# A change to a kernel

A Trainium2 kernel in raw Bass. Each change is traced through the code before it is run; then its result is given, and at the end why.

## The inputs

From the reference program:

~~~python
kernel_name = 'mk_perceiver_d4_seqx_r4_c9b012'
~~~

The reference program's inputs, by name, type and shape:

~~~text
x: float32 [32, 32, 256]
ctx_768: float32 [32, 257, 192]
L0_xattn_Wq: float32 [256, 256]
L0_xattn_bq: float32 [256]
L0_xattn_Wk: float32 [192, 256]
L0_xattn_bk: float32 [256]
L0_xattn_Wv: float32 [192, 256]
L0_xattn_bv: float32 [256]
L0_xattn_Wo: float32 [256, 256]
L0_xattn_bo: float32 [256]
L0_attn_Wq: float32 [256, 256]
L0_attn_Wk: float32 [256, 256]
L0_attn_Wv: float32 [256, 256]
L0_attn_Wo: float32 [256, 256]
L0_attn_Wqp: float32 [256, 256]
L0_attn_Wkp: float32 [256, 256]
L0_attn_lambda_raw: float32 [16]
L0_ffn_gate_w: float32 [256, 8]
L0_ffn_gate_b: float32 [8]
L0_ffn_w1: float32 [8, 256, 1024]
L0_ffn_b1: float32 [8, 1024]
L0_ffn_w2: float32 [8, 1024, 256]
L0_ffn_b2: float32 [8, 256]
L1_xattn_Wq: float32 [256, 256]
L1_xattn_bq: float32 [256]
L1_xattn_Wk: float32 [192, 256]
L1_xattn_bk: float32 [256]
L1_xattn_Wv: float32 [192, 256]
L1_xattn_bv: float32 [256]
L1_xattn_Wo: float32 [256, 256]
L1_xattn_bo: float32 [256]
L1_attn_w_qkv: float32 [256, 768]
L1_attn_w_out: float32 [256, 256]
L1_attn_b_out: float32 [256]
L1_attn_gamma: float32 [256]
L1_attn_beta: float32 [256]
L1_ffn_gate: float32 [256, 16]
L1_ffn_W1: float32 [16, 256, 512]
L1_ffn_b1: float32 [16, 512]
L1_ffn_W2: float32 [16, 512, 256]
L1_ffn_b2: float32 [16, 256]
L2_xattn_Wq: float32 [256, 512]
L2_xattn_Wk: float32 [192, 512]
L2_xattn_Wv: float32 [192, 512]
L2_xattn_Wo: float32 [512, 256]
L2_xattn_bo: float32 [256]
L2_attn_attention_mask: int32 [4, 512]
L2_attn_ln_attn_g: float32 [256]
L2_attn_ln_attn_b: float32 [256]
L2_attn_Wq: float32 [256, 256]
L2_attn_bq: float32 [256]
L2_attn_Wk: float32 [256, 256]
L2_attn_bk: float32 [256]
L2_attn_Wv: float32 [256, 256]
L2_attn_bv: float32 [256]
L2_attn_ln_conv_g: float32 [256]
L2_attn_ln_conv_b: float32 [256]
L2_attn_conv_w: float32 [256, 64, 4]
L2_attn_conv_b: float32 [256]
L2_attn_ln_boom_g: float32 [256]
L2_attn_ln_boom_b: float32 [256]
L2_attn_Wb: float32 [1024, 256]
L2_attn_bb: float32 [1024]
L2_attn_Wu: float32 [256, 1024]
L2_attn_bu: float32 [256]
L2_ffn_Wr: float32 [256, 8]
L2_ffn_br: float32 [8]
L2_ffn_W1: float32 [8, 256, 256]
L2_ffn_b1: float32 [8, 256]
L2_ffn_W2: float32 [8, 256, 256]
L2_ffn_b2: float32 [8, 256]
L3_xattn_Wq: float32 [256, 256]
L3_xattn_bq: float32 [256]
L3_xattn_Wk: float32 [192, 256]
L3_xattn_bk: float32 [256]
L3_xattn_Wv: float32 [192, 256]
L3_xattn_bv: float32 [256]
L3_attn_Wq: float32 [256, 16, 16]
L3_attn_Wk: float32 [256, 16, 16]
L3_attn_Wv: float32 [256, 16, 16]
L3_attn_Wout: float32 [16, 16, 256]
L3_ffn_qw: float32 [256, 256]
L3_ffn_qb: float32 [256]
L3_ffn_kw: float32 [256, 64]
L3_ffn_kb: float32 [64]
L3_ffn_vw: float32 [256, 64]
L3_ffn_vb: float32 [64]
L3_ffn_ow: float32 [256, 256]
L3_ffn_ob: float32 [256]
L3_ffn_gate_w: float32 [256, 8]
L3_ffn_w1: float32 [8, 256, 512]
L3_ffn_w2: float32 [8, 512, 256]
L3_ffn_norm1_w: float32 [256]
L3_ffn_norm2_w: float32 [256]
~~~

## The kernel

This version passes the check below. Parts that the changes do not touch are left out, as marked.

~~~python
from collections import namedtuple
from contextlib import ExitStack, contextmanager, nullcontext
import numpy as np
import concourse.bass as bass
from concourse import mybir
F32, F32R = mybir.dt.float32, mybir.dt.float32r
ALU = mybir.AluOpType
ACT = mybir.ActivationFunctionType
AX = mybir.AxisListType
ds = bass.ds
P = 128
B, S, D = 32, 32, 256
T = B * S
NT = T // P
BT = P // S
DC = D // P
LK, DK = 257, 192
LP = LK + LK % 2
BANK = 512
LN_EPS = 1e-5
RMS_EPS = 1e-6
NEG = -1.0e30
def most_blocks(n_exp, top):
    return (T * top + n_exp * (P - 1)) // P
def first_result():
    return -(-most_blocks(16, 3) * P // T) * T
def constants():
    p = np.arange(P)
# ... lines 29 to 35 stand in the diff
    out["before"] = (p[:, None] < p[None, :]).astype(f)
    out["ones"] = np.ones((P, P), f)
    out["tail16"] = ((p[:, None] < 4 * BT) & (p[:, None] // 4 == np.arange(BT)[None, :])).astype(f)
    out["tile8"] = (p[:, None] // 8 == np.arange(NT)[None, :]).astype(f)
    out["half2"] = (p[:, None] // 16 % 2 == np.arange(2)[None, :]).astype(f)
    out["quarter4"] = (p[:, None] // 16 % 4 == np.arange(4)[None, :]).astype(f)
    out["tail4"] = ((p[:, None] < 2 * BT) & (p[:, None] % BT == np.arange(BT)[None, :])).astype(f)
    out["down8"] = np.tile(8 - np.arange(8), (P, 1)).astype(f)
    out["down16"] = np.tile(16 - np.arange(16), (P, 1)).astype(f)
    out["steps"] = np.tile((P * np.arange(NT)).astype(f), (P, 1))
    out["firsts"] = np.tile((P * np.arange(most_blocks(16, 3) + 1)).astype(f), (P, 1))
    out["spare"] = (np.arange(most_blocks(16, 3))[None, :] * P + p[:, None] + 1 - first_result()).astype(f)
    out["row"] = np.tile(np.arange(P).astype(f), (P, 1))
    out["targets"] = (1 + np.arange(3 * NT)[None, :] * P + p[:, None]).astype(f)
    out["eps"] = np.tile(np.array([LN_EPS, RMS_EPS, LN_EPS ** 2], f), (P, 1))
    q = np.arange(P)[None, :]
# ... lines 52 to 61 left out
def context_tiles(c):
# ... lines 63 to 65 left out
    rows = c[:, 0:2 * P].reshape(NT, BT, 2, P, DK).transpose(3, 0, 1, 2, 4)
# ... lines 67 to 86 left out
def packs(i):
# ... lines 88 to 103 left out
    lam = np.repeat(g("lambda_raw"), 16)
# ... lines 105 to 123 left out
    def heads(w):
# ... lines 125 to 129 left out
    def moe(gate, bias, b1, b2, tiled=True):
# ... lines 131 to 144 left out
    return (np.stack([chunks(a) for a in w1]), np.stack([chunks(a) for a in w2]))
# ... lines 146 to 151 left out
def stage(k, names):
# ... lines 153 to 157 left out
    k.retired = list(sems.values())
# ... lines 159 to 163 left out
def buffers(k, dtype=F32, **shapes):
    with ExitStack() as ctx:
        k.buffers += 1
        made = {n: ctx.enter_context(k.nc.sbuf_tensor(f"{n}_{k.buffers}", list(s), dtype)) for n, s in shapes.items()}
        yield namedtuple("Buffers", made)(**made)
# ... lines 169 to 176 left out
FAR = ("ctx_turned", "ctx_rows", "ctx_tails")
# ... lines 178 to 182 left out
    views, at = {}, 0
# ... lines 184 to 194 left out
    return Weights(at=(k.weights_loaded[i % 2], 16 * (i // 2 + 1)), **views)
def place(k, name, wanted):
    at = 0
# ... lines 198 to 205 left out
def spread(ap, n, axis):
    shape = list(ap.shape)
    return ap.unsqueeze(axis).broadcast_to(shape[:axis] + [n] + shape[axis:])
# ... lines 209 to 231 left out
def load_early(k, sp, s, early, ahead=()):
    for dst, src, done in ahead:
        sp.dma_start(dst, src).then_inc(done, 16)
    for dst, src in early:
        sp.dma_start(dst, src).then_inc(s.early_loaded, 16)
    fetch_weights(k, sp)
    if early:
        sp.wait_ge(s.early_loaded, 16 * len(early))
def clear_diagonal(k, v, vx, cleared):
# ... lines 241 to 253 stand in the diff
    HT = NT // 2
    HI, LO = 0, 1
    TERMS = ((HI, HI), (HI, LO), (LO, HI))
    ws = [w for _, w, _, _ in jobs] + [w for _, w, _ in token_major]
    starts = [sum(w.shape[2] for w in ws[:n]) for n in range(len(ws) + 1)]
    units = [("channel", n, dst, bias, scale, m) for n, (dst, w, bias, scale) in enumerate(jobs)
             for m in range(w.shape[2] // P)]
    units += [("token", len(jobs) + n, dst, r_, None, q) for n, (dst, w, r_) in enumerate(token_major) for q in range(2)]
    owner = ["act" if n % 2 == 0 and (u[3] is None or (u[0] == "channel" and u[4] == 1.0)) else "dve"
             for n, u in enumerate(units)]
    total = {e: owner.count(e) for e in ("act", "dve")}
# ... lines 265 to 271 stand in the diff
            r = ctx.enter_context(buffers(k, F32R, x=[P, 2, DC, T], w=[P, 2, DC, starts[-1]]))
        if logits is not None:
            l = ctx.enter_context(buffers(k, logits=[logits.shape[2], T]))
        if ws and gain is not None:
            f = ctx.enter_context(buffers(k, x=[P, DC, T]))
        def turned_tiles(half, c):
# ... lines 278 to 280 left out
            return padded[:, c, half * 16:(half + 1) * 16, :], bank.rearrange("p (b s) -> p b s", s=S)
        def taken(n, half):
            return (s.taken_act if owner[n] == "act" else s.taken_dve, half * total[owner[n]] + rank[n] + 1)
# ... lines 284 to 288 left out
            tile = half * HT + 2 * at
            return dst[:, tile:tile + 2, :, 0:16], bank.rearrange("p (t h d) -> p t h d", t=2, d=16)
        @block.sync
        def _(sp):
            load_early(k, sp, s, early, ahead)
            if diagonal is not None:
# ... lines 295 to 301 stand in the diff
                for t in range(HT):
                    pe.wait_ge(s.norm_done, half * HT + t + 1)
                    for c in range(DC):
                        mm = nc.tensor.transpose(k.ps[:, 2 * half + c, t * P:(t + 1) * P],
                                                 z[:, half * HT + t, c * P:(c + 1) * P], k.ident)
                mm.then_inc(s.turned, 1)
# ... lines 308 to 333 left out
            if fold:
                first, second, bias = fold[0:3]
# ... lines 336 to 346 left out
                mm.then_inc(s.folded, 1)
# ... lines 348 to 358 left out
            if logits is not None:
                E = logits.shape[2]
# ... lines 361 to 372 left out
        def _(act):
            def round_weights(n):
                nc.scalar.copy(r.w[:, HI, :, starts[n]:starts[n + 1]], ws[n]).then_inc(s.w_hi, 1)
            def deviation(half):
                tiles = slice(half * HT, (half + 1) * HT)
                if known and half == 1:
                    return
                if known:
                    tiles = slice(0, NT)
                else:
                    act.wait_ge(s.aggr_done, (half + 1) * HT)
                if not once:
                    nc.scalar.activation(b.std[:, tiles], k.mv[:, tiles, 1], ACT.Sqrt, bias=k.eps[:, 0:1]).then_inc(s.std_done, 1)
                else:
                    nc.scalar.activation(b.std[:, tiles], k.mv[:, tiles, 1], ACT.Sqrt, bias=k.eps[:, 2:3],
                                         scale=1.0 + LN_EPS).then_inc(s.std_done, 1)
                    nc.scalar.activation(b.std1[:, tiles], k.mv[:, tiles, 1], ACT.Sqrt, bias=k.eps[:, 0:1]).then_inc(s.first_std, 1)
            def take_turned(half):
                tokens = slice(half * 512, (half + 1) * 512)
                act.wait_ge(s.turned, half + 1)
                for c in range(DC):
                    if ws and gain is None:
                        nc.scalar.copy(r.x[:, HI, c, tokens], k.ps[:, 2 * half + c, :]).then_inc(s.x_hi, 1)
                    elif ws:
                        nc.scalar.activation(f.x[:, c, tokens], k.ps[:, 2 * half + c, :], ACT.Identity,
                                             bias=shift[:, c:c + 1], scale=gain[:, c:c + 1]).then_inc(s.x_gained, 1)
# ... lines 399 to 404 left out
            def take_product(half, n):
                kind, _, _, bias, scale, m = units[n]
# ... lines 407 to 430 left out
            if fold:
                product, offset, scale = fold[3:6]
# ... lines 433 to 448 left out
            if logits is not None:
                for half in range(2):
                    tokens = slice(half * 512, (half + 1) * 512)
# ... lines 452 to 578 left out
def cross_attention(k, w, qt, given, clamp=None):
    nc = k.nc
    KB, VB, OB, SB, TB = 0, 2, 3, 4, 0
    TAIL, ONE = 2 * P, 16
# ... lines 583 to 945 left out
def absorbed_attention(k, w, qt, given, rows):
    nc = k.nc
    HD, NH, NG = 64, 8, 2
# ... lines 949 to 954 left out
    with stage(k, names) as (block, s), \
# ... lines 956 to 1079 left out
        def _(act):
            def exponentials(n, par):
                act.wait_ge(s.max_ready, n + 1)
                for g in range(NG):
                    last = nc.scalar.activation(b.p[:, par, g, :], k.ps[:, SB + g, 0:LK], ACT.Exp,
                                                bias=b.nmax[:, par, g:g + 1], accum_out=b.sums[:, par, g:g + 1])
# ... lines 1086 to 1089 left out
            def take_weighted(n, par):
                act.wait_ge(s.u_done, n + 1)
                act.wait_ge(s.rsum_ready, n + 1)
                for g in range(NG):
                    last = nc.scalar.activation(b.u[:, par, g, 0:DK], k.ps[:, UB, g * 256:g * 256 + DK], ACT.Copy,
                                                scale=b.rsum[:, par, g:g + 1])
# ... lines 1096 to 1159 left out
        def _(dve):
# ... lines 1161 to 1172 left out
            def reciprocals(n, par):
                dve.wait_ge(s.probs_ready, n + 1)
                nc.vector.reciprocal(b.rsum[:, par, :], b.sums[:, par, :]).then_inc(s.rsum_ready, 1)
# ... lines 1176 to 1248 left out
            add(NT - 1)
            note(NT - 1)
            settle(NT - 1)
def self_attention(k, w, sets, kx, v, vx, into, causal=False, relu=False, scale=0.25, after=None):
    nc = k.nc
    SB, TB, PB, OB, YB = 0, 4, 5, 6, 7
# ... lines 1255 to 1261 stand in the diff
        if i == 0 and m == 2 and e < 2:
            return "dve"
        return ("act", "dve", "pool")[m]
    def spreads(engine, i):
# ... lines 1266 to 1277 stand in the diff
            at = SB + 2 * (i % 2)
            return k.ps[:, at:at + 2, 0:DC * P].rearrange("p r (c h l) -> p r c h l", c=DC, h=4)
# ... lines 1280 to 1286 stand in the diff
                for engine, done in (("act", s.spread_act), ("dve", s.spread_dve), ("pool", s.spread_pool)):
                    if spreads(engine, i):
# ... lines 1289 to 1297 stand in the diff
                        for r in range(2):
                            rows = slice(r * 64, (r + 1) * 64)
                            for b_ in range(BT):
                                own = i * P + b_ * S
                                last = nc.tensor.matmul(k.ps[b_ * S:(b_ + 1) * S, at + r, c * P:(c + 1) * P],
                                                        queries[rows, c, own:own + S],
                                                        kx[rows, i % 2, m, c, :, b_ * S:(b_ + 1) * S],
                                                        start=not causal, stop=m == len(sets) - 1,
                                                        skip_group_check=True)
# ... lines 1307 to 1315 left out
            def probs_values(i):
                if i == 0:
                    pe.wait_ge(k.values_spread[0], first_half)
                if i == 4:
                    pe.wait_ge(k.values_spread[1], second_half)
# ... lines 1321 to 1356 left out
            if after == "turned":
                for half in range(2):
                    for t in range(4):
                        pe.wait_ge(s.z_ready, half * 4 + t + 1)
# ... lines 1361 to 1363 left out
                    last.then_inc(s.z_turned, 1)
        @block.scalar
        def _(act):
# ... lines 1367 to 1372 left out
            def probs(i):
                if relu:
                    act.wait_ge(s.scores_done, i + 1)
                    nc.scalar.activation(b.p[:, i % 2], score_banks(i), ACT.Relu, scale=scale).then_inc(s.probs_ready, 1)
                else:
                    act.wait_ge(s.shifted, i + 1)
                    nc.scalar.activation(b.p[:, i % 2], b.sc[:, i % 2], ACT.Exp, scale=scale).then_inc(s.probs_ready, 1)
# ... lines 1380 to 1383 left out
            for i in range(NT):
                act.wait_ge(s.turned_done, i + 1)
                nc.scalar.copy(b.pt[:].rearrange("p g q -> p (g q)"), k.ps[:, TB, :]).then_inc(s.turned_ready, 1)
                if i > 0:
                    act.wait_ge(s.ot_done, i)
                    nc.scalar.copy(b.ot[:].rearrange("p c q -> p (c q)"), k.ps[:, OB, 0:D]).then_inc(s.ot_ready, 1)
# ... lines 1390 to 1394 left out
            nc.scalar.copy(b.ot[:].rearrange("p c q -> p (c q)"), k.ps[:, OB, 0:D]).then_inc(s.ot_ready, 1)
            nc.scalar.activation(k.warm[:], k.eps[:, 0:1], ACT.Sqrt)
            if after == "added":
                act.wait_ge(s.settled, NT)
                nc.scalar.activation(b.root[:], k.mv[:, :, 1], ACT.Sqrt, bias=k.eps[:, 0:1]).then_inc(s.rooted, 1)
            if after == "turned":
                act.wait_ge(s.noted, NT)
                nc.scalar.activation(b.root[:], k.mv[:, :, 1], ACT.Sqrt, bias=k.eps[:, 1:2]).then_inc(s.rooted, 1)
                for half in range(2):
                    act.wait_ge(s.z_turned, half + 1)
# ... lines 1405 to 1407 left out
        def _(pool):
# ... lines 1409 to 1416 left out
            if w.bo is not None:
                pool.wait_ge(*w.at)
                nc.gpsimd.tensor_tensor(into[:], into[:], spread(w.bo, NT, 1), ALU.add).then_inc(s.y_biased, 1)
# ... lines 1420 to 1422 left out
        def _(dve):
# ... lines 1424 to 1429 left out
            def shift(i):
                if not relu:
# ... lines 1432 to 1436 left out
                    nc.vector.tensor_tensor(b.sc[:, i % 2], score_banks(i), spread(b.m[:, i % 2], S, 4), ALU.subtract).then_inc(s.shifted, 1)
            def normalize_outputs(i):
                dve.wait_ge(s.pv_done, i + 1)
                by_head = k.ps[:, PB, 0:16 * 17].rearrange("p (h d) -> p h d", d=17)
                sums = by_head[:, :, ONE]
                if relu:
                    nc.vector.tensor_scalar(b.sums[:], sums, 1e-6, None, ALU.add).then_inc(s.sums_ready, 1)
                    dve.wait_ge(s.sums_ready, i + 1)
                    sums = b.sums[:]
                nc.vector.reciprocal(b.rsum[:], sums).then_inc(s.rsum_ready, 1)
                dve.wait_ge(s.rsum_ready, i + 1)
                nc.vector.tensor_tensor(b.o[:], by_head[:, :, 0:16], spread(b.rsum[:], 16, 2), ALU.mult).then_inc(s.o_ready, 1)
# ... lines 1449 to 1453 left out
            def note(i):
                dve.wait_ge(s.y_added, i + 1)
                if after == "turned":
                    if i >= 2:
                        dve.wait_ge(s.noted, i - 1)
                    nc.vector.tensor_tensor_reduce(b.square[:, i % 2, :], into[:, i, :], into[:, i, :], 1.0 / D, 0.0, ALU.mult,
# ... lines 1460 to 1463 left out
                nc.vector.bn_aggr(k.mv[:, i, :], k.stats[:, i, :]).then_inc(s.settled, 1)
                if after == "added":
                    dve.wait_ge(s.settled, i + 1)
                    nc.vector.scalar_tensor_tensor(into[:, i, :], into[:, i, :], k.mv[:, i, 0:1], w.gamma, ALU.subtract,
                                                   ALU.mult).then_inc(s.scaled, 1)
            def note_sum(i):
# ... lines 1470 to 1475 stand in the diff
                nc.vector.tensor_tensor(k.x[:], k.x[:], spread(w.beta, NT, 1), ALU.add).then_inc(s.x_shifted, 1)
                dve.wait_ge(s.x_shifted, 1)
            shift(0)
            spread_keys(2)
            for i in range(NT):
                if i + 1 < NT:
# ... lines 1482 to 1492 left out
            if after is not None:
                dve.wait_ge(s.rooted, 1)
                nc.vector.reciprocal(b.inverse[:], b.root[:]).then_inc(s.inverted, 1)
                dve.wait_ge(s.inverted, 1)
            if after == "added":
                for i in range(NT):
                    dve.wait_ge(s.scaled, i + 1)
                    nc.vector.scalar_tensor_tensor(k.x[:, i, :], into[:, i, :], b.inverse[:, i:i + 1], k.x[:, i, :],
                                                   ALU.mult, ALU.add).then_inc(s.x_added, 1)
# ... lines 1502 to 1507 left out
            if after == "turned":
                for i in range(NT):
                    nc.vector.scalar_tensor_tensor(into[:, i, :], into[:, i, :], b.inverse[:, i:i + 1], w.gamma,
                                                   ALU.mult, ALU.mult).then_inc(s.z_ready, 1)
                dve.wait_ge(s.z_turned, 2)
                nc.vector.tensor_copy(k.ht[:, 1, 512:1024], k.ps[:, 3, :])
# ... lines 1514 to 1533 stand in the diff
                dve.wait_ge(s.exp_done, u + 1)
                nc.vector.tensor_scalar(b.f[:, u], amp[:, u], 1.0, None, ALU.add).then_inc(s.plus_done, 1)
                dve.wait_ge(s.plus_done, u + 1)
                nc.vector.scalar_tensor_tensor(amp[:, u], b.f[:, u], -1.0, amp[:, u], ALU.add,
                                               ALU.subtract).then_inc(s.rest_done, 1)
            def amplitude(u):
                dve.wait_ge(s.ln_done, u + 1)
                nc.vector.scalar_tensor_tensor(b.f[:, u], qk[:, u], 0.0, b.f[:, u], ALU.max, ALU.add).then_inc(s.sum_done, 1)
# ... lines 1542 to 1547 stand in the diff
                nc.vector.scalar_tensor_tensor(amp[:, u], qk[:, u], -1.0, qk[:, u], ALU.mult, ALU.max).then_inc(s.abs_done, 1)
            for u in range(2):
                plus(u)
            dve.wait_ge(s.lam_tanh, 1)
            nc.vector.tensor_scalar(b.lam[:, 1], b.lam[:, 0], 0.5, None, ALU.mult).then_inc(s.lam_done, 1)
            for u in range(2):
# ... lines 1554 to 1578 stand in the diff
            for u in range(2):
                act.wait_ge(s.abs_done, u + 1)
# ... lines 1581 to 1629 stand in the diff
    CAP = int(1.25 * T * top / E)
    W = NT * E
    down = k.down8 if E == 8 else k.down16
    mm_name = "step exp_done mask_ready spread_done comb_ready turned"
    with stage(k, mm_name) as (block, s), \
            buffers(k, l=[P, NT, E], r=[P, NT, E], eq=[P, NT, E], pick=[P, NT, E], mask=[P, NT, E], pr=[P, NT, E],
                    m=[P, NT], m1=[P, NT], sm=[P, NT], rs=[P, NT]) as b:
        @block.tensor
        def _(pe):
            if kind in ("sequence", "capacity"):
                pe.wait_ge(s.mask_ready, 1)
                flat = b.mask[:].rearrange("p t e -> p (t e)")
# ... lines 1642 to 1648 left out
                mm.then_inc(s.spread_done, 1)
# ... lines 1650 to 1655 left out
        def _(act):
            if kind != "sequence":
                act.wait_ge(s.step, EXP_AT[kind])
                nc.scalar.activation(b.pr[:], b.pr[:], ACT.Exp,
                                     scale=-1.0 if kind == "capacity" else 1.0).then_inc(s.exp_done, 1)
# ... lines 1661 to 1664 left out
        def _(dve):
# ... lines 1666 to 1696 left out
            if kind == "sequence":
                dve.sem_inc(s.mask_ready, 1)
                dve.wait_ge(s.spread_done, 1)
# ... lines 1700 to 1702 left out
            dve.wait_ge(s.exp_done, 1)
# ... lines 1704 to 1718 left out
            if kind == "capacity":
                step(nc.vector.tensor_tensor(b.pr[:], b.pr[:], over_experts(b.rs), ALU.mult))
                dve.wait_ge(s.spread_done, 1)
# ... lines 1722 to 1727 left out
def ffn(k, w, n_exp, hid, w1, w2, func, comb, comb_t, into, b1=None, row_bias=None, also=None, raw=None):
    nc = k.nc
    HC = hid // P
# ... lines 1731 to 1930 left out
def mixture(k, w, n_exp, hid, top, kind, w1, w2, func, b1, into, finish=None):
    nc = k.nc
    E, HC = n_exp, hid // P
# ... lines 1934 to 1942 left out
    with stage(k, names) as (block, s), \
# ... lines 1944 to 2079 left out
        def _(act):
            def body(n, par, turns):
                if b1 is not None:
                    act.wait_ge(b1_loaded[par], 16 * (turns + 1))
                for h in range(HC):
                    act.wait_ge(s.h_done, n * HC + h + 1)
                    if b1 is not None:
                        nc.scalar.activation(b.g[:, par, h, :], hidden_bank(par, h), func,
                                             bias=b.b1[:, par, h:h + 1]).then_inc(s.g_ready, 1)
# ... lines 2089 to 2093 left out
            nc.scalar.activation(f.pr[:], f.l[:] if kind == "capacity" else f.pr[:], ACT.Exp,
                                 scale=-1.0 if kind == "capacity" else 1.0).then_inc(s.exp_done, 1)
# ... lines 2096 to 2106 left out
            if finish is not None:
                for t in range(NT):
# ... lines 2109 to 2113 left out
                    if t % 4 == 3:
                        act.wait_ge(s.squared, t + 1)
                        nc.scalar.activation(fin.root[:, t - 3:t + 1], fin.mean[:, t - 3:t + 1], ACT.Sqrt,
                                             bias=k.eps[:, 1:2]).then_inc(s.rooted, 1)
# ... lines 2118 to 2136 left out
        def _(dve):
# ... lines 2138 to 2213 left out
            dve.wait_ge(s.exp_done, 1)
# ... lines 2215 to 2227 left out
            step(nc.vector.reciprocal(f.rs[:], f.sm[:]))
# ... lines 2229 to 2232 left out
            step(nc.vector.tensor_tensor(f.own[:], f.pick[:], spread(f.comb[:], top, 1), ALU.mult))
# ... lines 2234 to 2237 left out
            def body(n, par, turns, first=False, last=False):
                if not last:
                    take_turned(n + 1, 1 - par)
                if not first:
                    dve.wait_ge(sent[par], 16 * turns)
                dve.wait_ge(s.y_done, n + 1)
# ... lines 2244 to 2250 stand in the diff
            for par in range(2):
                body(par, par, 0, first=True)
            with dve.Fori(1, (NB - 1) // 2) as it:
                for par in range(2):
                    body(2 * it + par, par, it)
            for n in range((NB - 1) // 2 * 2, NB):
# ... lines 2257 to 2279 left out
            if finish is not None:
                def scale(t):
                    if t % 4 == 0:
                        dve.wait_ge(s.rooted, t // 4 + 1)
                        nc.vector.reciprocal(fin.inverse[:, t:t + 4], fin.root[:, t:t + 4]).then_inc(s.inverted, 1)
                        dve.wait_ge(s.inverted, t // 4 + 1)
                    nc.vector.scalar_tensor_tensor(into[:, t, :], into[:, t, :], fin.inverse[:, t:t + 1], finish,
                                                   ALU.mult, ALU.mult).then_inc(s.scaled, 1)
                dve.wait_ge(s.summed, NT * top)
                scale(0)
                for t in range(NT):
                    if t + 1 < NT:
                        scale(t + 1)
                    dve.wait_ge(s.scaled, t + 1)
# ... lines 2294 to 2319 left out
def pool_keys(k, q, key, v, into):
    nc = k.nc
    PAIRS = NT // 2
    with stage(k, "queries_averaged keys_ready keys_averaged values_ready added noted") as (block, s), \
# ... lines 2324 to 2340 left out
        def _(dve):
# ... lines 2342 to 2345 left out
            def add(pair):
                dve.wait_ge(s.values_ready, pair + 1)
                tiles = into[:, 2 * pair:2 * pair + 2, :]
# ... lines 2349 to 2369 left out
def wide_cross_attention(k, w, ht, given, turned, rows):
    nc = k.nc
    SB, PB, UB, XB, OB, QB = 0, 1, 2, 3, 4, 5
    SLOTS, REST = 3, DK + 1 - P
    names = ("loaded0 loaded1 loaded2 cleared padded q_done q_ready scores_done max_ready probs_ready tail_spread "
             "rsum_ready turned pt_ready u_done u_ready u_turned ut_ready o_done added noted")
    with stage(k, names) as (block, s), \
# ... lines 2377 to 2393 left out
        def _(pe):
# ... lines 2395 to 2419 left out
            def weighted_context(i):
                slot = i % SLOTS
                pe.wait_ge(s.pt_ready, i + 1)
                nc.tensor.matmul(k.ps[:, UB, 0:DK], b.pt[:, 2, :], given.tails[:, i, :], start=True, stop=False,
                                 skip_group_check=True)
                for half in range(2):
                    for j in range(BT):
                        mm = nc.tensor.matmul(k.ps[j * S:(j + 1) * S, UB, 0:DK], b.pt[:, half, j * S:(j + 1) * S],
                                              given.rows[:, slot, j, half, :], start=False, stop=half == 1,
                                              skip_group_check=True)
# ... lines 2430 to 2455 left out
        def _(act):
            def take_queries(i):
                act.wait_ge(s.q_done, i + 1)
                nc.scalar.activation(b.q0[:, i % 2, :], k.ps[:, QB + i % 2, 0:P], ACT.Identity, bias=given.bqk[:, 0:1])
                nc.scalar.activation(b.q1[:, i % 2, :], k.ps[0:REST, QB + i % 2, P:2 * P], ACT.Identity,
                                     bias=given.bqk[0:REST, 1:2]).then_inc(s.q_ready, 1)
            def exponentials(i):
                act.wait_ge(s.max_ready, i + 1)
                nc.scalar.activation(b.p[:], k.ps[:, SB, 0:LK], ACT.Exp, bias=b.nmax[:, 0:1],
                                     accum_out=b.sums[:, i % 2:i % 2 + 1]).then_inc(s.probs_ready, 1)
            def take_weighted(i):
                act.wait_ge(s.u_done, i + 1)
                act.wait_ge(s.rsum_ready, i + 1)
                nc.scalar.activation(b.u[:, 0:DK], k.ps[:, UB, 0:DK], ACT.Copy,
                                     scale=b.rsum[:, i % 2:i % 2 + 1]).then_inc(s.u_ready, 1)
# ... lines 2471 to 2482 left out
        def _(dve):
# ... lines 2484 to 2486 left out
            def spread_tails(i):
                dve.wait_ge(s.probs_ready, i + 1)
                nc.vector.tensor_scalar(b.pb[:, 0:BT], k.seq4, b.p[:, 2 * P:LK], None, ALU.mult).then_inc(s.tail_spread, 1)
                nc.vector.reciprocal(b.rsum[:, i % 2:i % 2 + 1], b.sums[:, i % 2:i % 2 + 1]).then_inc(s.rsum_ready, 1)
# ... lines 2491 to 2523 left out
def build(nc, args, packed, fields, order):
    k = Core()
    k.nc, k.stages, k.buffers, k.retired = nc, 0, 0, []
# ... lines 2527 to 2531 left out
    with ExitStack() as ctx:
        def sb(name, *shape):
            return ctx.enter_context(nc.sbuf_tensor(f"{name}_sb", list(shape), F32))
# ... lines 2535 to 2541 left out
        made, at = constants(), 0
# ... lines 2543 to 2545 left out
        k.ident, k.head8, k.seq4, k.causal, k.first = (
            made[n] for n in ("ident", "head8", "seq4", "causal", "first"))
        k.before, k.ones, k.down8, k.down16, k.mean = (made[n] for n in ("before", "ones", "down8", "down16", "mean"))
        k.eps = made["eps"]
        k.tail4, k.tile8 = made["tail4"], made["tile8"]
        k.half2, k.quarter4 = made["half2"], made["quarter4"]
        k.tail16 = made["tail16"]
# ... lines 2553 to 2558 stand in the diff
        k.context_ahead = [ctx.enter_context(nc.semaphore(f"context_ahead{n}")) for n in range(3)]
        k.raw_loaded = ctx.enter_context(nc.semaphore("raw_loaded"))
        k.stored = ctx.enter_context(nc.semaphore("stored"))
        k.values_spread = [ctx.enter_context(nc.semaphore(f"values_spread{h}")) for h in range(2)]
        k.values_due = 0
        k.fetched, k.fetch_to = 0, 2
# ... lines 2565 to 2568 left out
        for name in order:
# ... lines 2570 to 2572 left out
            if name == "L2_xattn":
                rows = place(k, "L3_xattn", "ctx_rows").rearrange("p (n h d) -> p n h d", n=B, h=2)
# ... lines 2575 to 2587 left out
            if name in ("L1_attn", "L3_attn", "L3_gqa"):
                with buffers(k, qt=[P, DC, T], kt=[P, DC, T], v=[P, NT, 16, 17], vx=[P, NT, BT, 4, 4, 17],
# ... lines 2590 to 2592 left out
                    self_attention(k, w, [(b.qt, b.kt)], b.kx, b.v, b.vx, k.x if name == "L3_attn" else k.z,
                                   causal=name == "L3_attn", relu=name == "L1_attn",
                                   after={"L1_attn": "added", "L3_gqa": "turned"}.get(name))
            if name == "L0_attn":
                with buffers(k, qk=[P, 2, DC, T], v=[P, NT, 16, 17], vx=[P, NT, BT, 4, 4, 17], far=[P, 4, DC, T]) as b:
                    ph, amp = b.far[:, 0:2], b.far[:, 2:4]
# ... lines 2599 to 2627 left out
            if name == "L3_xattn":
                turned, rows, tails = (place(k, name, field) for field in FAR)
                turned = turned.rearrange("p (i c j l) -> p i c j l", i=NT, c=2, j=BT)
                rows = rows.rearrange("p (i j h d) -> p i j h d", i=NT, j=BT, h=2)
                with buffers(k, qk=[P, DC, DK + 1], bqk=[P, DC], c0=[P, 3, BT, LK], c1=[DK + 1 - P, 3, BT, LK],
                             rows=[P, 3, BT, 2, DK], tails=[P, NT, DK]) as b:
# ... lines 2634 to 2692 left out
~~~

## The check

Each version is built for the chip and then run in the instruction-level simulator with its race detector on. The run must end, and the outputs must be finite and agree with the reference within bounds. A version can fail by a data race, a semaphore race, a deadlock, NaN or inf, wrong values, a read of memory that it has not written, or a refusal by the build. The simulator fills memory that was never written with NaN and refuses most reads of bytes that still belong to an earlier tile. The race detector takes semaphore waits and drains, with what follows from them, as order. Queue order serves between TensorE's matmuls and transposes, except in the row-tile case below; on another engine it does not order a compute instruction's write after an earlier compute instruction's read, whatever the distance. It also counts as data races, when nothing orders them, two engines on one PSUM bank and 32-partition quadrant, reads included; two matmuls from different row tiles of one tiling mode into one bank and quadrant; and two Pool instructions in which different Q7 cores both read or both write the same 16 partitions, the cores being counted from each operand's start partition. A wait on an engine's compute instruction covers its earlier compute instructions. Most reads of SBUF or PSUM bytes last written under another tensor's name are refused, padding included.

## Change 1, to the kernel above

~~~diff
--- before.py
+++ after.py
@@ -29,7 +29,7 @@
     f = np.float32
     out = {}
     out["ident"] = np.eye(P, dtype=f)
-    out["head8"] = (p[:, None] // 16 == np.arange(8)[None, :]).astype(f)
+    out["head8"] = (p[:, None] // 16 == np.arange(-24, 32)[None, :]).astype(f)
     out["seq4"] = (p[:, None] // S == np.arange(BT)[None, :]).astype(f)
     out["causal"] = np.where((p % S)[:, None] <= (p % S)[None, :], 0.0, NEG).astype(f)
     out["first"] = (p[:, None] == (p[None, :] // S) * S).astype(f)
@@ -241,13 +241,14 @@
     k.nc.gpsimd.memset(v[:, :, :, 16:17], 1.0).then_inc(cleared, 1)
     for half in range(2):
         k.nc.gpsimd.memset(vx[:, half * 4:(half + 1) * 4].rearrange("p i b e g d -> p (i b e g d)"), 0.0).then_inc(cleared, 1)
-def spread_values(k, sp, v, vx, half):
+def spread_values(k, sp, v, vx, half, kept):
     tiles = slice(half * 4, (half + 1) * 4)
-    for b_ in range(BT):
-        for e in range(4):
-            sp.dma_start(vx[e * S:(e + 1) * S, tiles, b_, e].rearrange("p i g d -> p i (g d)"),
-                         v[b_ * S:(b_ + 1) * S, tiles, 4 * e:4 * e + 4, :].rearrange("p i g d -> p i (g d)")).then_inc(
-                             k.values_spread[half], 16)
+    rows = k.values[half * 512:(half + 1) * 512]
+    sp.dma_start(rows.rearrange("(i p) c -> p i c", p=P), v[:, tiles].rearrange("p i h d -> p i (h d)")).then_inc(kept, 16)
+    sp.wait_ge(kept, 16)
+    for e in range(4):
+        sp.dma_start(vx[e * S:(e + 1) * S, tiles, :, e].rearrange("p i b g d -> p (i b) (g d)"),
+                     rows[:, e * 68:(e + 1) * 68].rearrange("(n p) c -> p n c", p=S)).then_inc(k.values_spread[half], 16)
 def prepare(k, src, z, ht=None, padded=None, jobs=(), token_major=(), gain=None, shift=None, w_at=None,
             early=(), clear_early=None, fold=None, ahead=(), known=False, once=False, logits=None, diagonal=None):
     nc = k.nc
@@ -265,7 +266,7 @@
     rank = [owner[:n].count(owner[n]) for n in range(len(units))]
     BANKS = 4
     names = ("stats_done aggr_done std_done rstd_done norm_done turned x_gained x_hi x_lo w_hi w_split product_done first_std first_rstd ht_c0 ht_c1 logits_done logits_taken "
-             "taken_act taken_dve early_loaded early_cleared folded diagonal_cleared")
+             "taken_act taken_dve early_loaded early_cleared folded diagonal_cleared values_kept")
     with stage(k, names) as (block, s), ExitStack() as ctx:
         b = ctx.enter_context(buffers(k, std=[P, NT], rstd=[P, NT], std1=[P, NT], rstd1=[P, NT]))
         if ws:
@@ -295,7 +296,7 @@
                 sp.wait_ge(s.diagonal_cleared, 2)
                 for q in range(2):
                     sp.wait_ge(*taken(len(units) - 2 + q, 0))
-                spread_values(k, sp, *diagonal, 0)
+                spread_values(k, sp, *diagonal, 0, s.values_kept)
         @block.tensor
         def _(pe):
             def turn(half):
@@ -1255,7 +1256,7 @@
     ONE = 16
     names = ("spread_act spread_dve spread_pool scores_done max_ready shifted probs_ready turned_done turned_ready pv_done "
              "sums_ready rsum_ready o_ready ot_done ot_ready y_done y_added y_biased noted settled x_shifted scaled rooted "
-             "inverted x_added z_ready z_turned")
+             "inverted x_added z_ready z_turned values_kept mask_set")
     def spreader(i, m, e):
         if len(sets) == 1:
             return "act" if e < 2 else "dve" if i == 0 else "pool"
@@ -1266,12 +1267,13 @@
         return [(m, e) for m in range(len(sets)) for e in range(4) if spreader(i, m, e) == engine]
     def spread_due(engine, i):
         return sum(len(spreads(engine, j)) for j in range(i + 1))
-    first_half, second_half = k.values_due + 256, k.values_due + 256
-    k.values_due += 256
+    first_half, second_half = k.values_due + 64, k.values_due + 64
+    k.values_due += 64
     with stage(k, names) as (block, s), \
             buffers(k, sc=[P, 2, 2, DC, 4, S], p=[P, 2, 2, DC, 4, S], m=[P, 2, 2, DC, 4], sums=[P, 16],
                     rsum=[P, 16], pt=[P, 4, P], o=[P, 16, 16], ot=[P, DC, P],
-                    square=[P, 2, D], root=[P, NT], inverse=[P, NT]) as b:
+                    square=[P, 2, D], root=[P, NT], inverse=[P, NT]) as b, \
+            buffers(k, F32R, mask=[2 * S, P], eye=[2 * S, 2 * S]) as r_:
         def own_quarter(i, m, e):
             return kx[:, i % 2, m, :, e, :], sets[m][1][:, :, i * P:(i + 1) * P]
         def score_banks(i):
@@ -1280,7 +1282,7 @@
         @block.sync
         def _(sp):
             if len(sets) == 1:
-                spread_values(k, sp, v, vx, 1)
+                spread_values(k, sp, v, vx, 1, s.values_kept)
         @block.tensor
         def _(pe):
             def scores(i):
@@ -1289,9 +1291,10 @@
                         pe.wait_ge(done, spread_due(engine, i))
                 at = SB + 2 * (i % 2)
                 if causal:
+                    pe.wait_ge(s.mask_set, 2)
                     for r in range(2):
                         rows = slice(r * S, (r + 1) * S)
-                        nc.tensor.matmul(k.ps[:, at + r, 0:DC * P], k.causal[rows, :], spread(k.ident[rows, rows], DC * 4, 1),
+                        nc.tensor.matmul(k.ps[:, at + r, 0:DC * P], r_.mask[rows, :], spread(r_.eye[rows, rows], DC * 4, 1),
                                          start=True, stop=False, skip_group_check=True)
                 for m, (queries, _) in enumerate(sets):
                     for c in range(DC):
@@ -1470,6 +1473,9 @@
                 dve.wait_ge(s.x_added, i + 1)
                 nc.vector.bn_stats(k.stats[:, i, :], k.x[:, i, :]).then_inc(s.noted, 1)
             spread_keys(0)
+            if causal:
+                nc.vector.tensor_copy(r_.mask[:], k.causal[0:2 * S, :]).then_inc(s.mask_set, 1)
+                nc.vector.tensor_copy(r_.eye[:], k.ident[0:2 * S, 0:2 * S]).then_inc(s.mask_set, 1)
             spread_keys(1)
             if after == "added":
                 dve.wait_ge(*w.at)
@@ -1514,20 +1520,22 @@
 def phase_features(k, w, qk, ph, amp, sn, cs, diagonal):
     nc = k.nc
     PI = float(np.float32(np.pi))
-    names = ("abs_done exp_done plus_done rest_done ln_done sum_done amp_done square_done sums_done root_done recip_done spread_done wide_done "
-             "tanh_done fold_done sin_done cos_done lam_tanh lam_done const_done scaled diagonal_cleared")
+    names = ("abs_done exp_done plus_done rest_done ln_done sum_done amp_done square_done sums_done root_done recip_done wide_done "
+             "tanh_done fold_done sin_done cos_done lam_tanh lam_done const_done divided heads_set diagonal_cleared kept0 kept1")
     with stage(k, names) as (block, s), \
-            buffers(k, f=[P, 2, DC, T], rms=[P, 2, 2, NT, DC, 8], eps=[P, 1], half=[P, 1], lam=[P, 2, DC]) as b:
-        def roots(u):
-            return b.f[:, u].rearrange("p c t -> p (c t)").rearrange("p (a ch) -> p a ch", ch=P)
+            buffers(k, f=[P, 2, DC, T], rms=[P, 2, 2, P], heads=[P, 4, 8, 16], eps=[P, 1], half=[P, 1], lam=[P, 2, DC]) as b:
         @block.gpsimd
         def _(pool):
+            for g in range(4):
+                rows = slice(g * 32, (g + 1) * 32)
+                nc.gpsimd.tensor_copy(b.heads[rows].rearrange("p q h d -> p (q h) d"),
+                                      spread(k.ident[rows, rows], 16, 2)).then_inc(s.heads_set, 1)
             clear_diagonal(k, *diagonal, s.diagonal_cleared)
         @block.sync
         def _(sp):
-            for half in range(2):
+            for half, kept in enumerate((s.kept0, s.kept1)):
                 sp.wait_ge(s.diagonal_cleared, half + 2)
-                spread_values(k, sp, *diagonal, half)
+                spread_values(k, sp, *diagonal, half, kept)
         @block.vector
         def _(dve):
             def plus(u):
@@ -1542,6 +1550,24 @@
                 dve.wait_ge(s.sum_done, u + 1)
                 dve.wait_ge(s.rest_done, u + 1)
                 nc.vector.tensor_tensor(amp[:, u], b.f[:, u], amp[:, u], ALU.subtract).then_inc(s.amp_done, 1)
+            def invert(u):
+                dve.wait_ge(s.root_done, u + 1)
+                nc.vector.reciprocal(b.rms[:, 1, u], b.rms[:, 0, u]).then_inc(s.recip_done, 1)
+            def divide(u):
+                dve.wait_ge(s.wide_done, u + 1)
+                for g in range(4):
+                    c, tokens = g // 2, slice(g % 2 * 512, g % 2 * 512 + 512)
+                    part = amp[:, u, c, tokens]
+                    if u == 0:
+                        last = nc.vector.scalar_tensor_tensor(part, part, b.lam[:, 1, c:c + 1], k.ps[:, 4 * u + g, :],
+                                                              ALU.mult, ALU.mult)
+                    else:
+                        last = nc.vector.tensor_tensor(part, part, k.ps[:, 4 * u + g, :], ALU.mult)
+                    last.then_inc(s.divided, 1)
+            def multiply(t, done, u):
+                dve.wait_ge(done, u + 1)
+                dve.wait_ge(s.divided, 4 * (u + 1))
+                nc.vector.tensor_tensor(t[:, u], t[:, u], amp[:, u], ALU.mult)
             nc.vector.memset(b.eps[:], 1e-6).then_inc(s.const_done, 1)
             nc.vector.memset(b.half[:], PI / 2).then_inc(s.const_done, 1)
             for u in range(2):
@@ -1554,25 +1580,27 @@
                 amplitude(u)
             dve.wait_ge(s.amp_done, 2)
             dve.wait_ge(s.lam_done, 1)
-            for done, t in ((s.sin_done, sn), (s.cos_done, cs)):
-                dve.wait_ge(done, 1)
-                for c in range(DC):
-                    nc.vector.scalar_tensor_tensor(t[:, 0, c], t[:, 0, c], b.lam[:, 1, c:c + 1], amp[:, 0, c],
-                                                   ALU.mult, ALU.mult).then_inc(s.scaled, 1)
-                dve.wait_ge(done, 2)
-                nc.vector.tensor_tensor(t[:, 1], t[:, 1], amp[:, 1], ALU.mult).then_inc(s.scaled, 1)
-            for u in range(2):
-                dve.wait_ge(s.root_done, u + 1)
-                nc.vector.reciprocal(b.rms[:, 1, u], b.rms[:, 0, u]).then_inc(s.recip_done, 1)
-            dve.wait_ge(s.scaled, 6)
-            for u in range(2):
-                for q in range(4):
-                    dve.wait_ge(s.wide_done, 4 * u + q + 1)
-                    for t in (sn, cs):
-                        part = t[:, u, q // 2, (q % 2) * 512:(q % 2) * 512 + 512]
-                        nc.vector.tensor_tensor(part, part, k.ps[:, 4 * u + q, :], ALU.mult)
+            dve.wait_ge(s.square_done, 2)
+            invert(0)
+            divide(0)
+            invert(1)
+            multiply(sn, s.sin_done, 0)
+            divide(1)
+            multiply(cs, s.cos_done, 0)
+            multiply(sn, s.sin_done, 1)
+            multiply(cs, s.cos_done, 1)
         @block.scalar
         def _(act):
+            def square(u):
+                act.wait_ge(s.amp_done, u + 1)
+                nc.scalar.activation(b.f[:, u], amp[:, u], ACT.Square).then_inc(s.square_done, 1)
+            def fold(u):
+                act.wait_ge(s.tanh_done, u + 1)
+                nc.scalar.activation(cs[:, u], ph[:, u], ACT.Abs).then_inc(s.fold_done, 1)
+            def root(u):
+                act.wait_ge(s.sums_done, u + 1)
+                nc.scalar.activation(b.rms[:, 0, u], k.ps[:, 4 + u, 0:P], ACT.Sqrt, bias=b.eps[:, 0:1],
+                                     scale=1.0 / 16).then_inc(s.root_done, 1)
             act.wait_ge(*w.at)
             nc.scalar.activation(b.lam[:, 0], w.lam, ACT.Tanh).then_inc(s.lam_tanh, 1)
             nc.scalar.activation(ph[:, 0], ph[:, 0], ACT.Tanh).then_inc(s.tanh_done, 1)
@@ -1581,49 +1609,47 @@
                 nc.scalar.activation(amp[:, u], amp[:, u], ACT.Exp, scale=-1.0).then_inc(s.exp_done, 1)
             nc.scalar.activation(ph[:, 1], ph[:, 1], ACT.Tanh).then_inc(s.tanh_done, 1)
             for u in range(2):
-                act.wait_ge(s.tanh_done, u + 1)
-                nc.scalar.activation(cs[:, u], ph[:, u], ACT.Abs).then_inc(s.fold_done, 1)
-            for u in range(2):
                 act.wait_ge(s.plus_done, u + 1)
                 act.wait_ge(s.rest_done, u + 1)
                 nc.scalar.activation(b.f[:, u], b.f[:, u], ACT.Ln).then_inc(s.ln_done, 1)
             act.wait_ge(s.const_done, 2)
+            fold(0)
+            square(0)
+            fold(1)
+            root(0)
+            square(1)
+            root(1)
             for u in range(2):
                 nc.scalar.activation(sn[:, u], ph[:, u], ACT.Sin, scale=PI).then_inc(s.sin_done, 1)
-            act.wait_ge(s.amp_done, 1)
-            nc.scalar.activation(b.f[:, 0], amp[:, 0], ACT.Square).then_inc(s.square_done, 1)
-            for u in range(2):
                 act.wait_ge(s.fold_done, u + 1)
                 nc.scalar.activation(cs[:, u], cs[:, u], ACT.Sin, bias=b.half[:, 0:1], scale=-PI).then_inc(s.cos_done, 1)
-            act.wait_ge(s.amp_done, 2)
-            nc.scalar.activation(b.f[:, 1], amp[:, 1], ACT.Square).then_inc(s.square_done, 1)
-            for u in range(2):
-                act.wait_ge(s.sums_done, u + 1)
-                nc.scalar.activation(b.rms[:, 0, u].rearrange("p t c h -> p (t c h)"), k.ps[:, 4 + u, 0:P], ACT.Sqrt,
-                                     bias=b.eps[:, 0:1], scale=1.0 / 16).then_inc(s.root_done, 1)
-            for u in range(2):
-                act.wait_ge(s.recip_done, u + 1)
-                inverse = b.rms[:, 1, u].rearrange("p t c h -> p (t c h)")
-                nc.scalar.copy(roots(u).rearrange("p a (h d) -> p (a h) d", d=16), spread(inverse, 16, 2)).then_inc(s.spread_done, 1)
         @block.tensor
         def _(pe):
-            for u in range(2):
+            def sums(u):
                 pe.wait_ge(s.square_done, u + 1)
-                for t in range(NT):
-                    for c in range(DC):
-                        at = (t * DC + c) * 8
-                        mm = nc.tensor.matmul(k.ps[:, 4 + u, at:at + 8], b.f[:, u, c, t * P:(t + 1) * P], k.head8,
+                for q in range(4):
+                    for g in range(4):
+                        at = g % 2 * 512 + q * P
+                        mm = nc.tensor.matmul(k.ps[g * 32:(g + 1) * 32, 4 + u, 0:P], k.head8[:, 24 - 8 * q:56 - 8 * q],
+                                              b.f[:, u, g // 2, at:at + P], start=q == 0, stop=q == 3, skip_group_check=True)
+                mm.then_inc(s.sums_done, 1)
+            def wide(u):
+                pe.wait_ge(s.recip_done, u + 1)
+                if u == 0:
+                    pe.wait_ge(s.heads_set, 4)
+                if u == 1:
+                    pe.wait_ge(s.root_done, 2)
+                for q in range(4):
+                    for g in range(4):
+                        rows = slice(g * 32, (g + 1) * 32)
+                        mm = nc.tensor.matmul(k.ps[:, 4 * u + g, q * P:(q + 1) * P],
+                                              b.heads[rows, q].rearrange("p h d -> p (h d)"), b.rms[rows, 1, u, :],
                                               start=True, stop=True)
-                mm.then_inc(s.sums_done, 1)
-            pe.wait_ge(s.root_done, 2)
-            for u in range(2):
-                pe.wait_ge(s.spread_done, u + 1)
-                for c in range(DC):
-                    for half in range(2):
-                        for t in range(4):
-                            mm = nc.tensor.transpose(k.ps[:, 4 * u + 2 * c + half, t * P:(t + 1) * P],
-                                                     roots(u)[:, (half * 4 + t) * DC + c, :], k.ident)
-                        mm.then_inc(s.wide_done, 1)
+                mm.then_inc(s.wide_done, 1)
+            sums(0)
+            sums(1)
+            wide(0)
+            wide(1)
 def gate(k, w, n_exp, top, kind, comb, comb_t):
     nc = k.nc
     E = n_exp
@@ -2244,7 +2270,7 @@
                 nc.vector.tensor_copy(b.y[:, par, :], k.ps[:, YB + par, 0:D]).then_inc(s.y_ready, 1)
             if b1 is not None:
                 dve.wait_ge(s.comb_turned, 1)
-                mask = k.tile8 if E == 8 else k.head8
+                mask = k.tile8 if E == 8 else k.head8[:, 24:32]
                 nc.vector.tensor_tensor(turned.comb_t[0:W], spread(k.ps[0:W, YB + 1, 0:P], NT, 1), spread(mask[0:W, :], P, 2),
                                         ALU.mult).then_inc(s.comb_spread, 1)
             take_turned(0, 0)
@@ -2553,6 +2579,7 @@
         k.steps, k.firsts, k.spare = (made[n] for n in ("steps", "firsts", "spare"))
         k.row, k.targets, k.dump = made["row"], made["targets"], first_result()
         k.rows = nc.dram_tensor("rows", (T, D), F32).ap()
+        k.values = nc.dram_tensor("values", (T, 16 * 17), F32).ap()
         k.results = nc.dram_tensor("results", (k.dump + 3 * T, D), F32).ap()
         k.ps = ctx.enter_context(nc.psum_tensor("ps", [P, 8, BANK], F32))
         k.weights_loaded = [ctx.enter_context(nc.semaphore(f"weights_loaded{h}")) for h in range(2)]
~~~

### Trace

1. Hunks in order.
- `head8` widens to [128, 56]; column j marks p//16 == j−24.
- `spread_values` goes through DRAM `k.values`: one store on `kept`, then 4 loads on `values_spread[half]`.
- `prepare` gains `values_kept` and passes it.
- `self_attention` gains `values_kept`, `mask_set`; dues 256 → 64; F32R `r_.mask` [64,128], `r_.eye` [64,64].
- The causal matmul reads `r_`, filled by two DVE copies.
- `phase_features`: `rms` [P,2,2,P], `heads` [P,4,8,16], `kept0/1`, `heads_set`, `divided`; all engines rewritten; banks 0–7.
- `mixture` uses `head8[:, 24:32]`.
- `k.values` is (1024, 272).

2. `spread_values`. Four loads × 16 = 64 per half, matching 64, 128, 192, 256 over the calls. Each `kept` is a stage semaphore used once and waited at 16. Source row n·32+p with n = i·4+b is v[b·32+p, tile i], columns e·68 on are heads 4e..4e+3, as before. Does `(i b)` merge? vx row: b stride 4·4·17 = 272, i stride 1088 = 4·272, so it merges. The next layer's overwrite of `k.values` follows PE's wait on `values_spread` and a stage end. The column-16 memset is `cleared` increment 1, below both waits.

3. `head8[:, 24:32]` equals the old table. Other readers of `k.head8` may stand in left-out lines.

4. Causal mask. DVE writes `r_.mask` and `r_.eye` as F32R, `mask_set` reaches 2, PE waits 2. Rows 0:32 go to bank `at`, rows 32:64 to `at+1`: two row tiles, two banks. The values 0 and 1 survive rounding, and −1e30 stays close to −1e30. The copies read only constants. Whether the builder accepts an F32R matmul followed by F32 accumulation, the Trainium skill does not say.

5. Pool copies into `heads`. Input `ident[rows, rows]` and output `heads[rows]` both start at g·32. Copy g covers partitions 32g..32g+31, disjoint between the four copies, so no 16 partitions are read or written twice. `clear_diagonal` touches other tensors from partition 0. Content: heads[32g+r, q, h, d] = (r == 8q+h). PE waits `heads_set` 4 before `wide(0)`.

6. `sums(u)` values. Slice start 24−8q: output column r is marked for p//16 == r−8q. For q=0 rows 0..7, q=3 rows 24..31, other rows add zero. Group g writes quadrant g of bank 4+u, chunk g//2, tokens g%2·512+q·128. `start=q == 0` clears only its own quadrant; the Trainium skill ("PSUM — Partial Sum Buffer") states groups in different quadrants of one bank are independent. All contract over 128 rows, one row tile. All 128 partitions, columns 0:128, are written before `root(u)` reads them.

7. `wide(u)` values. Bank 4u+g, columns q·128: out[(h d), tok] = rms[32g+8q+h, tok], which is chunk g//2, token g%2·512+q·128, matching `divide`. Repeated `start=True` clears bits, not data, and nothing accumulates. Lambda lands on amp[:,0] once, so sn = sin·amp·lam/rms as before.

8. Row tiles inside `wide`. Within one call row tile g writes only bank 4u+g. `wide(0)` uses banks 0–3, `wide(1)` banks 4–7, so no bank is shared across 32-row tiles. `wide(1)` overwrites banks 4 and 5 after `sums`; `pe.wait_ge(s.root_done, 2)` implies `sums_done` 2 and both ACT reads are complete. Banks 0–3 are untouched earlier in the stage.

9. Completion of `wide`. Only the last matmul (q=3, g=3, row tile 96) increments `wide_done`, yet DVE reads all four banks. The check says a wait on an engine's compute instruction covers its earlier compute instructions, and the Trainium skill ("TensorE: Matmul & The Clock Gate") states matmuls end in program order, so one increment on the last tile is sound. While DVE reads banks 0–3, ACT may read bank 5: disjoint.

10. `amp` overwritten in `divide`. Earlier readers: ACT `square(u)`, closed by `dve.wait_ge(s.square_done, 2)`; DVE's write in `amplitude`, closed by `amp_done` 2. `multiply` reads amp[:,u] after `divided` 4 (u=0) or 8 (u=1). `divide(1)` writes amp[:,1], which `multiply(sn, 0)` does not read. `b.lam[:,1]` is covered by `lam_done`.

11. `b.f`. `square(u)` writes f[:,u] after `amp_done` u+1. That instruction is the last DVE read of f[:,u], and it follows `ln_done` through `sum_done`. PE reads after `square_done`; the old `roots` rewrite is gone along with `spread_done` and `scaled`.

12. `ph`, `sn`, `cs`. `fold(u)` waits `tanh_done` u+1; `fold(1)` waits 2 before both Sin calls, so reads of ph are ordered. The cos call rewrites cs[:,u] after `fold_done` u+1. DVE waits `sin_done`/`cos_done` u+1. One question: `fold` moved later and writes cs, Sin writes sn. `ph, amp` occupy all of `far`; the call's `sn`, `cs` arguments are left out. If `cs` is `qk`, is DVE's read `max(qk, 0) + f` finished? `fold(0)` now stands after Ln(0), Ln(1) and before any wait on `amp_done`, while `amplitude(0)` reads qk[:,0] after `ln_done` 1.

13. Resolving step 12 from the passing code. The old `fold` wrote cs[:,u] before Ln, and `amplitude` read qk after Ln, so `cs` cannot be `qk` or the old values would be wrong. Could `cs` be `ph`'s memory? The old fold preceded Sin of ph, so no; `cs` is a separate buffer. For `sn`: the old Sin came right after Ln with no wait on `amp_done`, so `sn` is not `qk`. It may be `ph` in place; then Sin(u) writes ph[:,u] after fold(u) read it. Now: `root(1)` waits `sums_done` 2 ← `square_done` 2, and `square(1)` follows both folds on ACT, which covers them. In the other case nothing is shared.

14. Deadlock. ACT: `square(0)` needs `amp_done` 1, from DVE after `ln_done`, already issued. `root(0)` needs `sums(0)` ← `square_done` 1. `square(1)`, `root(1)` likewise. DVE: `square_done` 2, `root_done` 1, then `wide_done` 1 ← PE past `sums(1)` and `recip_done` 1, given just before. `invert(1)` gives `recip_done` 2 before `divide(1)`. Sin calls wait on no DVE count. The chain has no cycle.

15. Space. `rms` keeps 512 floats; `heads` adds 2 KiB, `r_` 768 B, constants 192 B per partition. The total cannot be formed. The layout of the wider constant (lines 52–61, 2543–2545) is left out.

16. Operands. `divide` has one PSUM input; its SBUF input and scalar start at partition 0. `wide` operands start at 0/32/64/96 together; `sums` outputs start at 0/32/64/96, all valid tile positions. The final `multiply` calls carry no increment, like the old last ones, and rely on the stage end.

17. Weighing. No printed line gives a certain fault. Remaining risks: builder refusal of the F32R mask matmul or partition-96 tiles, then space. The riskiest access is `wide(1)` overwriting banks 4 and 5, closed by `pe.wait_ge(s.root_done, 2)`, with the `amp` rewrite closed by `square_done` 2. The version is expected to pass.

Verdict before the run: it passes the check (chance of passing: 66 in 100).

### Result

The version failed with a data race.

~~~text
RaceCondition: Serialization hazard (Pool instruction with Q7 core 0 writing SBUF partitions 32-47 then Pool instruction with Q7 core 2 writing SBUF partitions 32-47): the earlier instruction is Pool instruction #187 and engine Pool is only synchronized with Pool instructions through #185 when the current instruction issues; two Q7 cores both reading, or both writing, the same 16 SBUF partitions at the same time can corrupt data and hang the Pool engine (seen on trn2 hardware). Make the Pool engine wait for the earlier instruction's completion before it issues the current one.
Earlier instruction:
I-4566 :  PL TensorCopy out=[dt.float32@heads_10_set+16384:[[512, 32], [1, 512]]] in=[dt.float32@consts_sb_set+35744:[[1116, 32], [1, 32], [0, 16]]]  update:S[heads_set_5]++1
Current instruction:
I-4569 :  PL Memset out=[dt.float32@v_6_set+16:[[2176, 128], [17, 128]]] mode=Const constant=1065353216  update:S[diagonal_cleared_5]++1
~~~

## Trying a fix

The message names `heads` copy #187 (output offset 16384 = 32·512, so g = 1) and the `v` memset that opens `clear_diagonal`. Cores are counted from each operand's start. The copy starts at partition 32, so core 0 writes 32-47; the memset starts at partition 0, so core 2 writes them. Different tensors do not matter. Copies g = 2 and g = 3 meet the memset the same way; g = 0 does not. Step 5 compared the copies only with each other. The change's new loop set this off by standing before `clear_diagonal` with no wait. A repair must make Pool wait for all four copies: `heads_set` at 4, already counted, does that. Putting the memsets first would need a wait too. The other printed Pool operands start at partition 0.

~~~diff
--- before.py
+++ after.py
@@ -1531,4 +1531,5 @@
                 nc.gpsimd.tensor_copy(b.heads[rows].rearrange("p q h d -> p (q h) d"),
                                       spread(k.ident[rows, rows], 16, 2)).then_inc(s.heads_set, 1)
+            pool.wait_ge(s.heads_set, 4)
             clear_diagonal(k, *diagonal, s.diagonal_cleared)
         @block.sync
~~~

The four copies raise `heads_set` to 4 without waiting on anything, so Pool's wait ends and every memset is ordered after every copy. The copies themselves cover disjoint partitions. No count changes, and no buffer is added. What remains is whatever the first fault hid: the DRAM round trip through `k.values`, the `sums` and `wide` tiles and the F32R mask matmul all still have to run, with values to match. Chance of passing: 82 in 100.

The patched version passed the check.

The run confirms that the single wait removes the reported hazard and that nothing behind it fails the check; the patched version was not run on a chip. The patch cures the fault: each memset of `clear_diagonal` now follows all four copies. It gives up the overlap of copies with memsets, including with the `g = 0` copy, which needed no order. The try's "A repair must make Pool wait for all four copies" is thus too strict: only the copies g = 1 to g = 3 had to be ordered against the memsets, and a wait that puts them after the memsets would also serve. Nothing else of the change is lost, and the printed code shows no second place to mend.

## Why change 1 failed

The deciding rule comes from the check and the message: cores are counted from an operand's start partition, and two cores may not write the same 16 partitions unordered, even in different tensors. In the passing kernel `clear_diagonal`'s three memsets all started at partition 0, so each core kept its partitions and no wait was needed.

The message says corruption and hangs were seen on trn2.

The trace in hindsight. Step 5 went wrong. Its comparison of the four copies with each other was sound, but it dismissed the next instruction: "`clear_diagonal` touches other tensors from partition 0." It assumed that different tensors cannot conflict and never numbered the cores.

The printed code held everything needed: `rows = slice(g * 32, (g + 1) * 32)`, the memset of `v[:, :, :, 16:17]` on all partitions, and no `pool.wait_ge` between them. In the failing version only PE waits on `heads_set`.

Step 17's "No printed line gives a certain fault" is therefore false. The trace named no second fault. None of its listed risks (the F32R mask matmul, partition-96 tiles, space) came true: the patch leaves those parts as they were, and the patched version built and passed in the simulator.

To carry over. When Pool instructions that no wait orders have operands with different start partitions, whether a change adds them, moves them or takes a wait away, number the Q7 cores from each operand's start partition, as the check does, whatever tensor it touches. Where two different cores both write, or both read, the same 16 partitions, look for something that orders the two: a wait by Pool on the earlier instruction or on a Pool compute instruction that comes between the two, a drain, or an order that follows from other waits.
